# Modulated S5 scan, feed-forward and sixteen-head attention with final layer norm

A Trainium2 kernel in Tile, and a series of changes to it. Each change is traced through the code, then its result is given.

A first loop walks chunks of 512 rows through layer norm, an S5 scan, a feed-forward part and the key, query and value projections, with `due` lists that interleave neighbouring chunks and DRAM tiles that hold the results. A second loop counts steps `j`; each block of one head pair and 512 queries takes `NP = 8` steps, and its scores are begun `AHEAD = 15` steps early. The maximum over the keys is found before the exponentials, and finished rows go through `fetch`, `divide`, `project`, `moments`, `deviation` and `last_norm` at steps set by `after` and `closing`. The code runs under `tc.manual_schedule()`, so each engine takes its work in code order, while semaphores for data and slots are generated from the accesses. Slots are few: `o4` and `y` have two each, and the PSUM tags `pt` and `m` have one.

## The inputs

The reference program's inputs, by name, type and shape:

~~~text
x: float32 [2, 2048, 512]
cond_1024: float32 [2, 512]
L0_cond_Wm: float32 [512, 3072]
L0_cond_bm: float32 [3072]
L0_cond_Lam_re: float32 [128]
L0_cond_Lam_im: float32 [128]
L0_cond_B_re: float32 [128, 512]
L0_cond_B_im: float32 [128, 512]
L0_cond_C_re: float32 [512, 128]
L0_cond_C_im: float32 [512, 128]
L0_cond_D_diag: float32 [512]
L0_cond_log_step: float32 [128]
L0_cond_Wc: float32 [512, 1024]
L0_cond_bc: float32 [1024]
L0_cond_W1: float32 [512, 2048]
L0_cond_b1: float32 [2048]
L0_cond_W2: float32 [2048, 512]
L0_cond_b2: float32 [512]
L1_cond_ln_g: float32 [512]
L1_cond_ln_b: float32 [512]
L1_cond_Wg: float32 [512, 512]
L1_cond_bg: float32 [512]
L1_cond_Wb: float32 [512, 512]
L1_cond_bb: float32 [512]
L1_cond_Wqkv: float32 [1536, 512]
L1_cond_bqkv: float32 [1536]
L1_cond_Wp: float32 [512, 512]
L1_cond_bp: float32 [512]
L1_cond_W1: float32 [2048, 512]
L1_cond_b1: float32 [2048]
L1_cond_W2: float32 [512, 2048]
L1_cond_b2: float32 [512]
~~~

## The kernel

This version passes the check below. Parts that the changes do not touch are left out, as marked.

~~~python
from contextlib import ExitStack
import concourse.bass as bass
import concourse.tile as tile
from concourse import mybir
from concourse.masks import make_identity
from concourse._compat import with_exitstack
F32 = mybir.dt.float32
HALF = mybir.dt.float32r
I32 = mybir.dt.int32
AF = mybir.ActivationFunctionType
ALU = mybir.AluOpType
AX = mybir.AxisListType
PSUM = bass.MemoryType.PSUM
DRAM = bass.MemoryType.DRAM
P = 128
EPS = 1e-5
ROUND = 12582912.0
LOG2E = 1.4426950408889634
LN2_HI = 0.693359375
LN2_LO = -2.12194440e-4
TWO_OVER_PI = 0.6366197723675814
PIO2_1 = 1.5703125
PIO2_2 = 4.837512969970703125e-4
PIO2_3 = 7.54978995489188216e-8
N_MOD = 10
SHIFT_A, SCALE_A, GATE_A, SHIFT_F, SCALE_F, GATE_F, SCALE_C, SHIFT_C, GAMMA, BETA = range(N_MOD)
V_D, V_B1, V_B2, V_LNG, V_LNB, V_BQ, V_BK, V_BV, V_BP = 40, 44, 60, 64, 68, 72, 76, 80, 84
V_LRE, V_LIM, V_STEP = 88, 89, 90
N_VECS = 91
# ... lines 30 to 51 left out
):
    nc = tc.nc
    NB, L, D = x.shape
    KC = D // P
    CH = 512
    TT = CH // P
    NCH = L // CH
    FC = w1.shape[1] // P
    NH, HD = 16, 32
    NG = D // P
    NKT = L // P
    NQ = L // CH
    const = ctx.enter_context(tc.tile_pool(name="const", bufs=1))
    small = ctx.enter_context(tc.tile_pool(name="small", bufs=2))
    dpool = ctx.enter_context(tc.tile_pool(name="dpool", bufs=1, space=DRAM))
    vec = const.tile([P, N_VECS], F32, name="vec")
    nc.sync.dma_start(vec, vecs)
    cond = const.tile([P, KC, NB], F32, name="cond")
    nc.sync.dma_start(cond, condT.rearrange("(k p) b -> p k b", p=P))
    ident = const.tile([P, P], F32, name="ident")
    make_identity(nc, ident)
    cond_q = const.tile([P, KC, 32], F32, name="cond_q")
    nc.gpsimd.memset(cond_q, 0.0)
    nc.gpsimd.tensor_copy(cond_q[:, :, :NB], cond)
    four = const.tile([P, NB], F32, name="four")
    mod = const.tile([P, N_MOD, KC, NB], F32, name="mod")
    u_scale = const.tile([P, KC, NB], F32, name="u_scale")
    z_scale = const.tile([P, KC, NB], F32, name="z_scale")
    z_shift = const.tile([P, KC, NB], F32, name="z_shift")
    gate_b2 = const.tile([P, KC, NB], F32, name="gate_b2")
    r_scale = const.tile([P, KC, NB], F32, name="r_scale")
    r_shift = const.tile([P, KC, NB], F32, name="r_shift")
    s_scale = const.tile([P, KC, NB], F32, name="s_scale")
    s_shift = const.tile([P, KC, NB], F32, name="s_shift")
    x2 = [dpool.tile([L, D], F32, name=f"x2_{b}") for b in range(NB)]
    kd = [dpool.tile([2, D, L], F32, name=f"kd_{b}") for b in range(NB)]
    qd = [dpool.tile([2, D, L], F32, name=f"qd_{b}") for b in range(NB)]
    vd = [dpool.tile([L, D], F32, name=f"vd_{b}") for b in range(NB)]
    od = [dpool.tile([D, L], F32, name=f"od_{b}") for b in range(NB)]
    sd = [dpool.tile([NH, L], F32, name=f"sd_{b}") for b in range(NB)]
    invd = [dpool.tile([NH, L], F32, name=f"invd_{b}") for b in range(NB)]
    def per_feature(at):
        return vec[:, at : at + KC].unsqueeze(2).to_broadcast([P, KC, NB])
    def rsqrt(v, y, n):
        nc.vector.tensor_scalar(
            y.bitcast(I32), v.bitcast(I32), -0.5, float(0x5F3759DF), ALU.mult, ALU.add
        )
        for _ in range(3):
            a = small.tile([P, n], F32, name="rs_a", tag=f"rs_a{n}")
            nc.vector.tensor_mul(a, y, y)
            b = small.tile([P, n], F32, name="rs_b", tag=f"rs_b{n}")
            nc.vector.tensor_mul(b, a, v)
            c = small.tile([P, n], F32, name="rs_c", tag=f"rs_c{n}")
            nc.vector.tensor_scalar(c, b, -0.5, 1.5, ALU.mult, ALU.add)
            nc.vector.tensor_mul(y, y, c)
    def ln_stats(src, n, mean, rstd):
        mv = small.tile([P, n, 2], F32, name="ln_mv", tag=f"ln_mv{n}")
        for t in range(n):
            st = small.tile([P, 6], F32, name="ln_st", tag="ln_st", bufs=4)
            nc.vector.bn_stats(st, src[:, t, :])
            nc.vector.bn_aggr(mv[:, t, :], st)
        v = small.tile([P, n], F32, name="ln_v", tag=f"ln_v{n}")
        nc.vector.tensor_scalar(v, mv[:, :, 1], EPS, None, ALU.add)
        nc.vector.tensor_copy(mean, mv[:, :, 0])
        rsqrt(v, rstd, n)
    def normalise(dst, src, mean, rstd, t):
        nc.vector.tensor_scalar(
            dst, src, mean[:, t : t + 1], rstd[:, t : t + 1], ALU.subtract, ALU.mult
        )
    def to_features(dst, xn, scale, shift, b, k, psum, tag):
        pt = psum.tile([P, CH], F32, name="pt_tf", tag=tag)
        for t in range(TT):
            nc.tensor.transpose(pt[:, t * P : (t + 1) * P], xn[:, t, k * P : (k + 1) * P], ident)
        nc.scalar.activation(
            dst[:, k, :], pt, AF.Identity,
            bias=shift[:, k, b : b + 1], scale=scale[:, k, b : b + 1],
        )
    def halves(hi, lo, psum, bias):
        nc.scalar.activation(hi, psum, AF.Identity, bias=bias, scale=1.0)
        nc.vector.scalar_tensor_tensor(lo, psum, bias, hi.bitcast(F32), ALU.add, ALU.subtract)
    def along_rows(dst, cols, psum, tag):
        pt = psum.tile([P, CH], F32, name="pt_ar", tag=tag)
        for k in range(KC):
            nc.tensor.matmul(
                pt[:, k * P : (k + 1) * P], cols[k].to_broadcast([P, P]), ident,
                start=True, stop=True,
            )
        nc.scalar.copy(dst, pt)
    ctx.enter_context(tc.manual_schedule())
    early, late = ExitStack(), ExitStack()
    xnp = late.enter_context(tc.tile_pool(name="xnp", bufs=1))
    xlate = late.enter_context(tc.tile_pool(name="xlate", bufs=1))
    wlate = late.enter_context(tc.tile_pool(name="wlate", bufs=1))
    work1 = late.enter_context(tc.tile_pool(name="work", bufs=2))
    banks = [late.enter_context(tc.tile_pool(name="ps_a", bufs=1, space=PSUM))]
    banks.append(early.enter_context(tc.tile_pool(name="ps_b", bufs=1, space=PSUM)))
    ps1 = early.enter_context(tc.tile_pool(name="ps", bufs=2, space=PSUM, side="right"))
    xpool = early.enter_context(tc.tile_pool(name="xpool", bufs=1, side="right"))
    wts = early.enter_context(tc.tile_pool(name="wts", bufs=1, side="right"))
    s5c = early.enter_context(tc.tile_pool(name="s5c", bufs=1, side="right"))
    gates = early.enter_context(tc.tile_pool(name="gates", bufs=1, side="right"))
    feat = early.enter_context(tc.tile_pool(name="feat", bufs=1, side="right"))
    s5w = early.enter_context(tc.tile_pool(name="s5w", bufs=1, side="right"))
    class Banks:
        def tile(self, shape, dtype, name, tag=None):
            banks.append(banks.pop(0))
            return banks[-1].tile(shape, dtype, name=name, tag="ps")
# ... lines 159 to 162 left out
    def load_x(b, c):
        i = index[b, c] % 3
        xt[b, c] = (xlate if i == 1 else xpool).tile([P, TT, D], F32, name=f"x_{b}_{c}", tag=f"x{i}")
        nc.sync.dma_start(
            xt[b, c], x[b, c * CH : (c + 1) * CH, :].rearrange("(t p) d -> p t d", p=P)
        )
    sources = [(w_mod, 512 * i) for i in range(6)] + [(w_c, 0), (w_c, 512), (w_gT, 0), (w_bT, 0)]
    wms = {}
    def load_mod(m, pool, tag):
        src, at = sources[m]
        wms[m] = pool.tile([P, KC, D], F32, name=f"wm{m}", tag=tag)
        nc.sync.dma_start(wms[m], src[:, at : at + D].rearrange("(k p) f -> p k f", p=P))
    def modulate(pm, *ms, first=0):
        for i, m in enumerate(ms, first):
            w = wms.pop(m)
            pq = ps1.tile([P, D], F32, name="pq", tag="ph")
# ... lines 179 to 182 left out
            quarters = work1.tile([P, D], F32, name="quarters", tag="hid", bufs=3)
# ... lines 184 to 187 left out
    def modulated(pm, *ms):
        for i, m in enumerate(ms):
            at = slice(i * KC * NB, (i + 1) * KC * NB)
            nc.vector.tensor_tensor(
                mod[:, m], pm[:, at].rearrange("p (k b) -> p k b", b=NB), per_feature(4 * m), ALU.add
            )
# ... lines 194 to 196 left out
    br = s5w.tile([P, D], F32, name="br", tag="m2")
    bi = s5w.tile([P, D], F32, name="bi", tag="m3")
    c2_re = s5c.tile([P, D], F32, name="c2_re")
    c2_im = s5c.tile([P, D], F32, name="c2_im")
# ... lines 201 to 208 left out
    w1_sb = wts.tile([P, KC, FC * P], F32, name="w1_sb")
    w2_sb = wts.tile([P, FC, D], F32, name="w2_sb")
# ... lines 211 to 215 left out
    def col(name):
        return s5c.tile([P, 1], F32, name=name)
    def ts(dst, a, s1, s2, op0, op1=None):
        if op1 is None:
            nc.vector.tensor_scalar(dst, a, s1, None, op0)
        else:
            nc.vector.tensor_scalar(dst, a, s1, s2, op0, op1)
    def stt(dst, a, s, b, op0, op1):
        nc.vector.scalar_tensor_tensor(dst, a, s, b, op0, op1)
    def poly(dst, r, cs):
        ts(dst, r, cs[-1], None, ALU.mult)
        for c in reversed(cs[1:-1]):
            stt(dst, dst, c, r, ALU.add, ALU.mult)
        ts(dst, dst, cs[0], None, ALU.add)
    def exp_full(dst, a, n):
        q, k, r = col(f"{n}q"), col(f"{n}k"), col(f"{n}r")
        ts(q, a, 88.0, -87.0, ALU.min, ALU.max)
        ts(k, q, LOG2E, ROUND, ALU.mult, ALU.add)
        ts(k, k, ROUND, None, ALU.subtract)
        stt(r, k, -LN2_HI, q, ALU.mult, ALU.add)
        stt(r, k, -LN2_LO, r, ALU.mult, ALU.add)
        poly(dst, r, [1.0, 1.0, 1 / 2, 1 / 6, 1 / 24, 1 / 120, 1 / 720, 1 / 5040])
        e = s5c.tile([P, 1], I32, name=f"{n}e")
        ts(e, k, 127.0, 8388608.0, ALU.add, ALU.mult)
        nc.vector.tensor_mul(dst, dst, e.bitcast(F32))
# ... lines 241 to 267 left out
    t_re = s5c.tile([P, CH], F32, name="t_re")
    t_im = s5c.tile([P, CH], F32, name="t_im")
# ... lines 270 to 278 left out
    def phases():
        n = 1
        ta = s5w.tile([P, CH], F32, name="ta", tag="m0")
        tb = s5w.tile([P, CH], F32, name="tb", tag="m1")
        while n < CH:
            neg = s5c.tile([P, 1], F32, name="neg")
# ... lines 285 to 306 left out
    bT_re = s5c.tile([P, KC, P], F32, name="bT_re")
    bT_im = s5c.tile([P, KC, P], F32, name="bT_im")
    bb_re = s5w.tile([P, D], F32, name="bb_re", tag="m4")
    bb_im = s5w.tile([P, D], F32, name="bb_im", tag="m5")
# ... lines 311 to 317 left out
    def gate_row(b, name, cols):
        g = gates.tile([P, D], F32, name=f"{name}_{b}", tag=name)
        along_rows(g, [cols[:, k, b : b + 1] for k in range(KC)], ones, None)
        gate[b, name] = g
    def normalised(b, c):
        xc = xt[b, c]
        mean = small.tile([P, TT], F32, name="mean")
        rstd = small.tile([P, TT], F32, name="rstd")
        ln_stats(xc, TT, mean, rstd)
        xn = xnp.tile([P, TT, D], F32, name="xn")
        for t in range(TT):
            normalise(xn[:, t, :], xc[:, t, :], mean, rstd, t)
        xns[b, c] = xn
    def features(b, c, k, scale, shift, tag):
        if k == 0:
            fts[b, c] = (wlate if tag == "hT" else feat).tile([P, KC, CH], F32, name="fT", tag=tag)
        to_features(fts[b, c], xns[b, c], scale, shift, b, k, ones, None)
    def tag_of(b, c):
        return f"f{index[b, c] % 2}"
    def s5_features(b, c, k):
        features(b, c, k, u_scale, mod[:, SHIFT_A], tag_of(b, c))
    def s5_in(b, c):
        uT = fts.pop((b, c))
        bu = []
        for w in (bT_re, bT_im):
            pu = ones.tile([P, CH], F32, name="pu")
            for k in range(KC):
                nc.tensor.matmul(pu, w[:, k, :], uT[:, k, :], start=k == 0, stop=k == KC - 1)
            bu.append(pu)
        bus[b, c] = bu
    def s5_turn(b, c):
        bu = bus.pop((b, c))
        m = [s5w.tile([P, CH], F32, name=f"m{i}") for i in range(6)]
        nc.vector.tensor_mul(m[0], bu[0], t_re)
        nc.vector.tensor_mul(m[3], bu[0], t_im)
        nc.vector.tensor_mul(m[1], bu[1], t_im)
        nc.vector.tensor_mul(m[2], bu[1], t_re)
        nc.vector.tensor_add(m[0], m[0], m[1])
        nc.gpsimd.tensor_tensor(m[2], m[2], m[3], ALU.subtract)
        bus[b, c] = m
    def s5_scan(b, c):
# ... lines 359 to 370 left out
        for i, h in enumerate((h_re, h_im)):
            keep = small.tile([P, 1], F32, name=f"last{i}")
# ... lines 373 to 375 left out
    def s5_direct(b, c, tiles=range(TT)):
        xc, xn = xt[b, c], xns[b, c]
        for t in tiles:
            nc.gpsimd.tensor_tensor(xn[:, t, :], xn[:, t, :], gate[b, "r_scale"], ALU.mult)
            nc.gpsimd.tensor_tensor(xc[:, t, :], xc[:, t, :], gate[b, "r_shift"], ALU.add)
            nc.gpsimd.tensor_tensor(xc[:, t, :], xc[:, t, :], xn[:, t, :], ALU.add)
    def s5_out(b, c, t):
        xc = xt[b, c]
        h_re, h_im = hs[b, c]
        cols = slice(t * P, (t + 1) * P)
        pa = ones.tile([P, CH], F32, name="pa")
        nc.tensor.matmul(pa, h_re[:, cols], c2_re, start=True, stop=False)
        nc.tensor.matmul(pa, h_im[:, cols], c2_im, start=False, stop=True)
        g = work1.tile([P, D], F32, name="gated")
        nc.vector.tensor_mul(g, pa, gate[b, "gate_a"])
        nc.gpsimd.tensor_tensor(xc[:, t, :], xc[:, t, :], g, ALU.add)
    def ff_norm(b, c):
        normalised(b, c)
        for t in range(TT):
            nc.gpsimd.tensor_tensor(xt[b, c][:, t, :], xt[b, c][:, t, :], gate[b, "gb2"], ALU.add)
    def ff_features(b, c, k):
        features(b, c, k, z_scale, z_shift, tag_of(b, c))
    def ff_first(b, c, f):
        ph = ps1.tile([P, CH], F32, name="ph")
        for k in range(KC):
            nc.tensor.matmul(
                ph, w1_sb[:, k, f * P : (f + 1) * P], fts[b, c][:, k, :], start=k == 0, stop=k == KC - 1
            )
        hids[f] = work1.tile([P, CH], F32, name="hid", bufs=3)
        nc.scalar.activation(
            hids[f], ph, AF.Gelu_apprx_tanh, bias=vec[:, V_B1 + f : V_B1 + f + 1], scale=1.0
        )
    def ff_second(b, c, f):
        if f == 0:
            pos[b, c] = ps1.tile([P, TT, D], F32, name="po", bufs=1)
        hid = hids.pop(f)
        for t in range(TT):
            nc.tensor.matmul(
                pos[b, c][:, t, :], hid[:, t * P : (t + 1) * P], w2_sb[:, f, :],
                start=f == 0, stop=f == FC - 1,
            )
    def ff_out(b, c):
        xc, po = xt[b, c], pos.pop((b, c))
        for t in range(TT):
            g = work1.tile([P, D], F32, name="gated")
            nc.vector.tensor_mul(g, po[:, t, :], gate[b, "gate_f"])
            nc.gpsimd.tensor_tensor(xc[:, t, :], xc[:, t, :], g, ALU.add)
    def at_norm(b, c):
        normalised(b, c)
        xc = xt.pop((b, c))
        for t in range(TT):
            nc.gpsimd.tensor_tensor(xc[:, t, :], xc[:, t, :], bp_row, ALU.add)
        nc.sync.dma_start(x2[b][c * CH : (c + 1) * CH, :].rearrange("(t p) d -> p t d", p=P), xc)
    def at_features(b, c, k):
        features(b, c, k, s_scale, s_shift, "hT")
    def at_heads(b, c, i):
# ... lines 432 to 434 left out
        pk = ones.tile([P, CH], F32, name="pk")
# ... lines 436 to 439 left out
        hi = work1.tile([P, CH], HALF, name="hi")
        lo = work1.tile([P, CH], HALF, name="lo", bufs=1)
# ... lines 442 to 444 left out
    def at_values(b, c, t, beside_norm=False):
        pv = ones.tile([P, CH], F32, name="pv")
# ... lines 447 to 450 left out
        vt = work1.tile([P, D], F32, name="vt", tag="gated")
        if beside_norm:
            nc.scalar.copy(vt, pv)
            nc.gpsimd.tensor_tensor(vt, vt, bv_row, ALU.add)
        else:
            nc.vector.tensor_add(vt, pv, bv_row)
        nc.sync.dma_start(vd[b][c * CH + t * P : c * CH + (t + 1) * P, :], vt)
    def s5_gates(b):
        gate_row(b, "r_scale", r_scale)
        gate_row(b, "r_shift", r_shift)
        gate_row(b, "gate_a", mod[:, GATE_A])
    start = order[0]
    spare = ps1.tile([P, TT, D], F32, name="spare", tag="po", bufs=1)
    modulate(spare[:, 0], SHIFT_A, SCALE_A)
    for dst, src in ((bT_re, bb_re), (bT_im, bb_im)):
        pb = ones.tile([P, CH], F32, name="pb")
# ... lines 467 to 491 left out
    tmp = small.tile([P, KC, NB], F32, name="zs")
# ... lines 493 to 505 left out
    load_mod(9, wlate, "hT")
    load_x(*order[1])
    wkqv = []
    for name, src in (("wk", w_kT), ("wq", w_qT), ("wv", w_vT)):
        w = wlate.tile([P, KC, D], F32, name=name)
        nc.sync.dma_start(w, src.rearrange("(k p) f -> p k f", p=P))
        wkqv.append(w)
    wk, wq, wv = wkqv
    bv_row = wlate.tile([P, D], F32, name="bv_row")
    bp_row = wlate.tile([P, D], F32, name="bp_row")
    def rest_of_mod():
        pm = ones.tile([P, 2 * KC * NB], F32, name="pm")
        modulate(pm, GAMMA, BETA)
        modulated(pm, GAMMA, BETA)
        nc.vector.tensor_mul(s_scale, mod[:, GAMMA], per_feature(V_LNG))
        nc.vector.tensor_mul(s_shift, mod[:, GAMMA], per_feature(V_LNB))
        nc.vector.tensor_add(s_shift, s_shift, mod[:, BETA])
    def rows_of_biases():
        along_rows(bv_row, [vec[:, V_BV + k : V_BV + k + 1] for k in range(KC)], ones, None)
        along_rows(bp_row, [vec[:, V_BP + k : V_BP + k + 1] for k in range(KC)], ones, None)
    for i, now in enumerate(order):
        due = {(f, h): [] for f in range(FC + 1) for h in range(2)}
        ahead = order[i + 1] if i + 1 < len(order) else None
        behind = order[i - 1] if i else None
        def quarters_from(f, what, chunk):
            for k in range(KC):
                due[f + k // 2, k % 2].append((what, *chunk, k))
        if i == 0:
            due[1, 1].append((rest_of_mod,))
            due[2, 1].append((rows_of_biases,))
        if behind:
            due[0, 1].append((at_norm, *behind))
            quarters_from(2, at_features, behind)
            for j in range(2 * KC):
                due[4 + j, 1].append((at_heads, *behind, j))
            for t in range(TT):
                if ahead:
                    due[12 + t, 1].append((at_values, *behind, t))
        if ahead:
            if ahead[1] == 0:
                due[3, 0].append((s5_gates, ahead[0]))
                due[3, 1].append((gate_row, ahead[0], "gb2", gate_b2))
            due[3, 1].append((normalised, *ahead))
            quarters_from(5, s5_features, ahead)
            due[7, 1].append((s5_in, *ahead))
            due[7, 1].append((s5_turn, *ahead))
            due[8, 1].append((s5_scan, *ahead))
            due[8, 1].append((s5_direct, *ahead))
            quarters_from(10, s5_out, ahead)
            due[12, 0].append((ff_norm, *ahead))
            quarters_from(14, ff_features, ahead)
        if i + 2 < len(order):
            due[3, 1].append((load_x, *order[i + 2]))
        def run_due(at):
            for what, *args in due[at]:
                what(*args)
# ... lines 562 to 569 left out
        if ahead and ahead[0] != now[0]:
            gate_row(ahead[0], "gate_f", mod[:, GATE_F])
    early.close()
    banks.pop(1 if banks[0].name == "ps_a" else 0)
    left = []
    for chunk in order[-2:]:
        for t in range(TT):
            left.append((at_values, *chunk, t, chunk != order[-1]))
    for j in range(2 * KC):
        left.insert(TT + j, (at_heads, *order[-1], j))
    for k in range(KC):
        left.insert(TT + k, (at_features, *order[-1], k))
    NX = 10
    NY = NKT - NX
    YW = NY * P // 2
    kpools = [ctx.enter_context(tc.tile_pool(name="kpool0", bufs=2, side="right"))]
    qpool = ctx.enter_context(tc.tile_pool(name="qpool", bufs=4, side="right"))
    ring = ctx.enter_context(tc.tile_pool(name="ring", bufs=21, side="right"))
    rows_r = ctx.enter_context(tc.tile_pool(name="rows_r", bufs=2, side="right"))
    ps = ctx.enter_context(tc.tile_pool(name="ps2", bufs=1, space=PSUM, side="right"))
    dsum = ctx.enter_context(tc.tile_pool(name="dsum", bufs=3, space=DRAM))
    ISQ = 1.0 / float(D) ** 0.5
    NPAIR = NH // 2
# ... lines 593 to 597 left out
    for n, (b, p, _) in enumerate(blocks):
        if (b, p) not in pairs:
            pairs.append((b, p))
            opens.append(n)
    pair_of = [pairs.index((b, p)) for b, p, _ in blocks]
    kst, qst, shifts, runs, tops = {}, {}, {}, {}, {}
    kept, probs, outs, ends = {}, {}, {}, {}
    def load_k(i):
        b, p = pairs[i]
        for e in range(2):
            f = slice(HD * (2 * p + e), HD * (2 * p + e + 1))
            ks = kpools[i % 2].tile([P, L], HALF, name="ks")
            for r in range(4):
                nc.sync.dma_start(ks[32 * r : 32 * r + 32, :].bitcast(F32), kd[b][r % 2, f, :])
            kst[i, e] = ks
    def load_q(n):
        b, p, c = blocks[n]
        qs = qpool.tile([P, 2, CH], HALF, name="qs")
        for e in range(2):
            f = slice(HD * (2 * p + e), HD * (2 * p + e + 1))
            for i in range(4):
                at = slice(32 * i, 32 * i + 32)
                nc.sync.dma_start(qs[at, e, :].bitcast(F32), qd[b][i // 2, f, c * CH : (c + 1) * CH])
        qst[n] = qs
    def load_v(i):
        b, p = pairs[i]
        for e in range(2):
            f = slice(HD * (2 * p + e), HD * (2 * p + e + 1))
            nc.sync.dma_start(vst[i % 2][:, :, 2 * e, :], vd[b][:, f].rearrange("(t p) d -> p t d", p=P))
    def raw_scores(n, kt):
        s = ps.tile([P, 2, CH], F32, name="s", bufs=2)
        for e in range(2):
            nc.tensor.matmul(
                s[:, e, :], kst[pair_of[n], e][:, kt * P : (kt + 1) * P], qst[n][:, e, :],
                start=True, stop=True,
            )
        return s
    def keep(n, kt):
        s = raw_scores(n, kt)
        x = ring.tile([P, 2, CH], F32, name="x")
        nc.scalar.copy(x, s)
        kept[n, kt] = x
        if kt == 1:
            runs[n] = rows_r.tile([P, 2, CH], F32, name="run")
        if kt > 0:
            nc.vector.tensor_tensor(runs[n], s, kept[n, 0] if kt == 1 else runs[n], ALU.max)
    def across(n, e, t):
        if (e, t) == (0, 0):
            tops[n] = small.tile([P, 2 * TT, 2], F32, name="top", bufs=3)
        m = ps.tile([P, 2, CH], F32, name="m")
        for i in range(2):
            k = NX * P + i * YW
            nc.tensor.matmul(
                m[:, i, :YW], qst[n][:, e, t * P : (t + 1) * P], kst[pair_of[n], e][:, k : k + YW],
                start=True, stop=True,
            )
        j = e * TT + t
        nc.vector.tensor_reduce(tops[n][:, j, 0:1], m[:, :, :YW], AX.XY, ALU.max, negate=True)
    def turn_run(n, e):
        pt = ps.tile([P, TT, P], F32, name="pt_run", tag="pt")
        for t in range(TT):
            nc.tensor.transpose(pt[:, t, :], runs[n][:, e, t * P : (t + 1) * P], ident)
        nc.vector.tensor_reduce(tops[n][:, e * TT : (e + 1) * TT, 1], pt, AX.X, ALU.max, negate=True)
        if e == 1:
            neg = small.tile([P, 2 * TT], F32, name="neg", bufs=3)
            nc.vector.tensor_reduce(neg, tops[n], AX.X, ALU.min)
            tops[n] = neg
            runs.pop(n)
    def spread(n):
        pt = ps.tile([P, CH], F32, name="pt_neg", tag="pt")
        nc.tensor.transpose(pt[: 2 * TT, :P], tops.pop(n), ident)
        row = small.tile([2 * TT, P], F32, name="neg_row")
        nc.scalar.copy(row, pt[: 2 * TT, :P])
        flat = dsum.tile([1, 2 * CH], F32, name="flat")
        nc.sync.dma_start(flat.rearrange("o (t p) -> (o t) p", p=P), row)
        shift = rows.tile([P, 2, CH], F32, name="shift")
        nc.sync.dma_start(shift.rearrange("p e q -> p (e q)"), flat.to_broadcast([P, 2 * CH]))
        shifts[n] = shift
    def take_off(n, kt):
        x = kept[n, kt]
        nc.gpsimd.tensor_tensor(x, x, shifts[n], ALU.add)
    def make(n, kt):
        s = raw_scores(n, kt)
        x = ppool.tile([P, 2, CH], F32, name="pT")
        nc.vector.tensor_tensor(x, s, shifts[n], ALU.add)
        kept[n, kt] = x
    def exponentials(n, kt):
        x = kept.pop((n, kt))
        nc.scalar.activation(x, x, AF.Exp)
        probs[n, kt] = x
    def weighted(n, kt, first, final):
        if first:
            outs[n] = ps_o.tile([P, CH], F32, name="o")
        x = probs.pop((n, kt))
        v = vst[pair_of[n] % 2]
        for e in range(2):
# ... lines 694 to 697 left out
        if final:
            b, p, c = blocks[n]
            raw = work.tile([P, CH], F32, name="raw")
            nc.scalar.copy(raw, outs.pop(n))
            cols = slice(c * CH, (c + 1) * CH)
            for e in range(2):
                j = 2 * p + e
                nc.sync.dma_start(sd[b][j : j + 1, cols], raw[32 + 32 * e : 33 + 32 * e, :])
            for e in range(2):
                j = 2 * p + e
                if n == len(blocks) - 1:
                    dst = ends["o"][1][64 + HD * e : 64 + HD * e + HD, 1, :]
                else:
                    dst = od[b][HD * j : HD * j + HD, cols]
                nc.sync.dma_start(dst, raw[96 * e : 96 * e + 32, :])
    held, ending = {}, {}
    def last_rows(b):
        g_row = rows.tile([P, D], F32, name="g_row", bufs=1)
        along_rows(g_row, [s_scale[:, k, b : b + 1] for k in range(KC)], ps, "pt")
        t_row = rows.tile([P, D], F32, name="t_row", bufs=1)
        along_rows(t_row, [s_shift[:, k, b : b + 1] for k in range(KC)], ps, "pt")
        ending[b] = g_row, t_row
    def fetch_sums(b, c, heads=slice(0, NH), width=64):
        src = sd[b][heads, c * CH : (c + 1) * CH].rearrange("h (s i) -> h s i", i=width)
        sm = small.tile([P, 64], F32, name="sm")
        rows_used = src.shape[0] * src.shape[1]
        nc.sync.dma_start(sm[:rows_used, :width], src)
        held[b, c, "sm"] = sm[:rows_used, :width]
    def invert(b, c, heads=slice(0, NH), width=64):
        sm = held.pop((b, c, "sm"))
        nc.vector.reciprocal(sm, sm)
        nc.sync.dma_start(invd[b][heads, c * CH : (c + 1) * CH].rearrange("h (s i) -> h s i", i=width), sm)
    def fetch(b, qt):
        at = slice(qt * P, (qt + 1) * P)
        o4 = work.tile([P, NG, P], F32, name="o4")
        nc.sync.dma_start(o4, od[b][:, at].rearrange("(g r) q -> r g q", r=P))
        by = work.tile([P, NG, P], F32, name="by")
        heads = invd[b][:, at].rearrange("(g j) q -> j g q", j=4)
# ... lines 736 to 739 left out
        xr = work.tile([P, D], F32, name="xr", bufs=3)
        nc.sync.dma_start(xr, x2[b][at, :])
        held[b, qt] = o4, by, xr
    def divide(b, qt):
        o4, by, xr = held[b, qt]
        nc.gpsimd.tensor_tensor(o4, o4, by, ALU.mult)
        held[b, qt] = o4, xr
    def project(b, qt, groups=tuple(range(NG))):
        o4, h, *py = held[b, qt]
        if py:
            py = py[0]
        elif len(groups) == NG:
            py = ps.tile([P, 2, CH], F32, name="py2", tag="m")[:, 0, :]
        else:
            py = ps.tile([P, CH], F32, name="py", tag="pt")
        for g in groups:
            nc.tensor.matmul(py, o4[:, g, :], wp[:, g, :], start=g == 0, stop=g == NG - 1)
        held[b, qt] = o4, h, py
    def moments(b, qt):
        o4, h, py = held[b, qt]
        nc.vector.tensor_add(h, py, h)
        st = small.tile([P, 6], F32, name="st3")
        nc.vector.bn_stats(st, h)
        mv = small.tile([P, 2], F32, name="mv3", bufs=4)
        nc.vector.bn_aggr(mv, st)
        ht = h
        if b != LB:
            ht = o4.rearrange("p g q -> p (g q)")
            nc.gpsimd.tensor_tensor(ht, h, ending[b][1], ALU.add)
        held[b, qt] = h, ht, mv
    def deviation(b, qt, part):
        h, ht, mv, *w = held[b, qt]
        if part == 0:
            dev = ps.tile([P, 3], F32, name="dev", tag="pt")
            half = small.tile([P, 1], F32, name="half3")
            y = small.tile([P, 1], F32, name="scale3", bufs=3)
            v = dev[:, 0:1]
            nc.vector.tensor_scalar(v, mv[:, 1:2], EPS, None, ALU.add)
            nc.vector.tensor_scalar(half, v, -0.5, None, ALU.mult)
            nc.vector.tensor_scalar(
                y.bitcast(I32), v.bitcast(I32), -0.5, float(0x5F3759DF), ALU.mult, ALU.add
            )
        else:
            dev, half, y = w
        c = dev[:, 1:2]
        for _ in range(1 + part):
            nc.vector.tensor_scalar(c, y, y, half, ALU.mult, ALU.mult)
            nc.vector.scalar_tensor_tensor(y, c, 1.5, y, ALU.add, ALU.mult)
        if part == 0:
            held[b, qt] = h, ht, mv, dev, half, y
        else:
            shift = small.tile([P, 1], F32, name="shift3", bufs=3)
            nc.vector.tensor_scalar(c, mv[:, 0:1], y, None, ALU.mult)
            nc.vector.tensor_scalar(shift, c, -1.0, None, ALU.mult)
            held[b, qt] = h, ht, y, shift
    def last_norm(b, qt):
        h, ht, scale, shift = held.pop((b, qt))
        y = work.tile([P, D], F32, name="y")
        nc.scalar.activation(y, h, AF.Identity, bias=shift, scale=scale)
        if b == LB:
            nc.gpsimd.tensor_tensor(h, h, ending[b][1], ALU.add)
        nc.gpsimd.tensor_tensor(y, y, ending[b][0], ALU.mult)
        nc.gpsimd.tensor_tensor(y, y, ht, ALU.add)
        nc.sync.dma_start(out[b, qt * P : (qt + 1) * P, :], y)
    LB, LC = NB - 1, NQ - 1
    def spare(name):
        return ring.tile([P, 2, CH], F32, name=name, tag="x")
    def end_fetch():
        cols = slice(LC * CH, (LC + 1) * CH)
        ends["o"] = [spare("o01"), spare("o23")]
        ends["by"] = [spare("by01"), spare("by23")]
        ends["h"] = [spare("h01"), spare("h23")]
        for g in range(NG - 1):
            nc.sync.dma_start(ends["o"][g // 2][:, g % 2, :], od[LB][g * P : g * P + P, cols])
            end_divisors(range(4 * g, 4 * g + 4))
        for t in range(TT):
            at = slice((LC * TT + t) * P, (LC * TT + t + 1) * P)
            nc.sync.dma_start(ends["h"][t // 2][:, t % 2, :], x2[LB][at, :])
    def end_fetch_more():
        cols = slice(LC * CH, (LC + 1) * CH)
        nc.sync.dma_start(ends["o"][1][: P // 2, 1, :], od[LB][D - P : D - P // 2, cols])
    def end_divisors(heads):
        cols = slice(LC * CH, (LC + 1) * CH)
        for j in heads:
            at = slice(HD * (j % 4), HD * (j % 4) + HD)
            nc.sync.dma_start(
                ends["by"][j // 8][at, j // 4 % 2, :], invd[LB][j : j + 1, cols].to_broadcast([HD, CH])
            )
    def end_divide(g):
        o, by = ends["o"][g // 2][:, g % 2, :], ends["by"][g // 2][:, g % 2, :]
        nc.gpsimd.tensor_tensor(o, o, by, ALU.mult)
    def end_project(groups):
        if "py" not in ends:
            ends["py"] = [ps.tile([P, 2, CH], F32, name="py4", tag="s", bufs=2) for _ in range(2)]
        for t in range(TT):
            for g in groups:
                nc.tensor.matmul(
                    ends["py"][t // 2][:, t % 2, :], ends["o"][g // 2][:, g % 2, t * P : (t + 1) * P],
                    wp[:, g, :], start=g == 0, stop=g == NG - 1,
                )
    def end_last():
        late = slice(NH - 4, NH)
        fetch_sums(LB, LC, late, 32)
        invert(LB, LC, late, 32)
        end_divisors(range(NH - 4, NH))
        o, by = ends["o"][1][:, 1, :], ends["by"][1][:, 1, :]
        nc.vector.tensor_tensor(o, o, by, ALU.mult)
        end_project([NG - 1])
        g_row, t_row = ending[LB]
        mv = small.tile([P, TT, 2], F32, name="mv4")
        for t in range(TT):
            h, py = ends["h"][t // 2][:, t % 2, :], ends["py"][t // 2][:, t % 2, :]
            nc.vector.tensor_add(h, py, h)
            st = small.tile([P, 6], F32, name="st3")
            nc.vector.bn_stats(st, h)
            nc.vector.bn_aggr(mv[:, t, :], st)
        v = small.tile([P, TT], F32, name="v4")
        scale = small.tile([P, TT], F32, name="scale4")
        shift = small.tile([P, TT], F32, name="shift4")
        nc.vector.tensor_scalar(v, mv[:, :, 1], EPS, None, ALU.add)
        rsqrt(v, scale, TT)
        nc.vector.scalar_tensor_tensor(shift, mv[:, :, 0], -1.0, scale, ALU.mult, ALU.mult)
        for t in range(TT):
            qt = LC * TT + t
            h = ends["h"][t // 2][:, t % 2, :]
            y = ends["o"][t // 2][:, t % 2, :]
            nc.scalar.activation(y, h, AF.Identity, bias=shift[:, t : t + 1], scale=scale[:, t : t + 1])
            nc.gpsimd.tensor_tensor(h, h, t_row, ALU.add)
            nc.vector.tensor_tensor(y, y, g_row, ALU.mult)
            nc.vector.tensor_tensor(y, y, h, ALU.add)
            nc.sync.dma_start(out[LB, qt * P : (qt + 1) * P, :], y)
    AHEAD = 15
    NP = 8
    twice = (3, 7)
    keeps, m = [], 0
    for i in range(NP):
        w = 2 if i in twice else 1
        keeps.append(list(range(m, m + w)))
        m += w
    uses, kx, ky = [], 0, NX
    for i in range(NP):
        if (i + AHEAD) % NP in twice:
            uses.append([kx, kx + 1])
            kx += 2
        else:
            uses.append([kx, ky])
            kx += 1
            ky += 1
    assert m == NX and kx == NX and ky == NKT
    due = {}
    def after(j, what, *args):
        due.setdefault(j, []).append((what, args))
    def closing(j, what, *args):
        due.setdefault(j + 0.5, []).append((what, args))
    N = len(blocks)
    FIRST = -AHEAD - 8
    OPEN = -4
    for i, n in enumerate(opens):
        free = NP * (max(m for m in range(N) if pair_of[m] == i - 2) + 1) if i > 1 else FIRST
        after(max(free, NP * n - AHEAD - 7) if i > 1 else max(FIRST, NP * n - AHEAD - 7), load_k, i)
        after(max(OPEN + 2, NP * n - 9), load_v, i)
    for n in range(N):
        after(max(FIRST + 1 + n, NP * n - AHEAD - 6), load_q, n)
        after(NP * n - AHEAD + NP + 1, turn_run, n, 0)
        after(NP * n - AHEAD + NP + 3, turn_run, n, 1)
        after(NP * n - AHEAD + NP + 4, spread, n)
    for b in range(NB):
        for c in range(NQ):
            j = NP * (blocks.index((b, NPAIR - 1, c)) + 1) + 1
            if (b, c) == (LB, LC):
                most = slice(0, NH - 4)
                j = NP * (N - 1) - 2
                after(j - 3, fetch_sums, b, c, most)
                after(j - 1, invert, b, c, most)
                after(j + 1, end_fetch)
                after(NP * (N - 1) + 3, end_fetch_more)
                for g in range(NG - 1):
                    after(j + 5 + g, end_divide, g)
                after(NP * N + 2, end_project, list(range(NG - 1)))
                after(NP * N + 20, end_last)
                continue
            after(j, fetch_sums, b, c)
            after(j + 2, invert, b, c)
            if c == 0:
                after(j + 2, last_rows, b) if b == LB else after(NP * (NPAIR * NQ * (b + 1) + 2), last_rows, b)
            for t in range(TT):
                qt = c * TT + t
                if b == LB:
                    k = j + 3 + 2 * t
                    after(k + 3, project, b, qt)
                    after(k + 3, moments, b, qt)
                else:
                    k = NP * (NPAIR * NQ * (b + 1) + 2 + 3 * qt // 2) + 3
                    for g in range(NG):
                        after(k + 3 + g, project, b, qt, (g,))
                    closing(k + 6, moments, b, qt)
                last = k + 3 if b == LB else k + 6
                after(k, fetch, b, qt)
                after(k + 2, divide, b, qt)
                closing(last + 1, deviation, b, qt, 0)
                closing(last + (1 if b == LB else 2), deviation, b, qt, 1)
                after(last + (3 if b == LB else 4), last_norm, b, qt)
    def run_due(j):
        for what, args in due.pop(j, ()):
            what(*args)
    def block_at(j):
        n, i = divmod(j, NP)
        return (n, i) if 0 <= n < N else (None, i)
    for j in range(FIRST, NP * N + 2):
        if j == OPEN:
            assert not left
            late.close()
            fixed = ctx.enter_context(tc.tile_pool(name="fixed", bufs=1))
            kpools.append(ctx.enter_context(tc.tile_pool(name="kpool1", bufs=2)))
            ppool = ctx.enter_context(tc.tile_pool(name="ppool", bufs=2))
            rows = ctx.enter_context(tc.tile_pool(name="rows", bufs=2))
            work = ctx.enter_context(tc.tile_pool(name="work2", bufs=2))
            ps_o = ctx.enter_context(tc.tile_pool(name="ps_o", bufs=1, space=PSUM))
            vst = [fixed.tile([P, NKT, 3, HD], F32, name=f"v{i}") for i in range(2)]
            for v in vst:
                nc.gpsimd.memset(v[:, :, 1, :], 1.0)
            wp = fixed.tile([P, KC, D], F32, name="wp")
        if j == 2:
            nc.sync.dma_start(wp, w_pT.rearrange("(k p) f -> p k f", p=P))
        if j == NP:
            nc.gpsimd.tensor_scalar(wp, wp, ISQ, None, ALU.mult)
        run_due(j)
        n, i = block_at(j + AHEAD)
        todo = list(keeps[i]) if n is not None else []
        now, k = block_at(j)
        if now is not None and uses[k][1] >= NX:
# ... lines 971 to 975 left out
        for kt in todo:
            keep(n, kt)
        if j == -AHEAD - 1:
            at_norm(*order[-1])
            pieces = TT
        elif -AHEAD <= j < -AHEAD + 2:
            pieces = 2
        elif j >= -AHEAD + 2:
            pieces = -(-len(left) // (OPEN - j)) if j < OPEN else 0
        else:
            pieces = 0
        for _ in range(pieces):
            what, *args = left.pop(0)
            what(*args)
        if now is not None:
# ... lines 991 to 998 left out
        if n is not None:
            for h, kt in enumerate(uses[i]):
                weighted(n, kt, i == 0 and h == 0, i == NP - 1 and h == 1)
    for j in sorted(due):
        run_due(j)
def kernel(**inputs):
# ... lines 1005 to 1009 left out
    def cols(v):
        return v.reshape(-1, P).T
# ... lines 1012 to 1042 left out
    args = [
        nc.dram_tensor(k, v.shape, mybir.dt.from_np(v.dtype), kind="ExternalInput").ap()
        for k, v in feeds.items()
    ]
    args.append(nc.dram_tensor("out_0", a["x"].shape, F32, kind="ExternalOutput").ap())
# ... lines 1048 to 1051 left out
~~~

## The check

Each version is built for the chip and then run in the instruction-level simulator with its race detector on. The run must end, and the outputs must be finite and agree with the reference within bounds. A version can fail by a data race (a PSUM bank conflict among them), a semaphore race, a deadlock, NaN or inf, wrong values, a read of memory that it has not written, or a refusal by the build. The simulator fills memory that was never written with NaN and refuses most reads of bytes that still belong to an earlier tile. Tile gives a tile its slot at its first write; tiles of one tag take their slots in the order in which the code first writes them, while other ready work may be reordered; a deadlock over slots is found when the kernel is built.

## Change 1, to the kernel above

~~~diff
--- before.py
+++ after.py
@@ -762,10 +762,8 @@
         nc.vector.bn_stats(st, h)
         mv = small.tile([P, 2], F32, name="mv3", bufs=4)
         nc.vector.bn_aggr(mv, st)
-        ht = h
-        if b != LB:
-            ht = o4.rearrange("p g q -> p (g q)")
-            nc.gpsimd.tensor_tensor(ht, h, ending[b][1], ALU.add)
+        ht = o4.rearrange("p g q -> p (g q)")
+        nc.gpsimd.tensor_tensor(ht, h, ending[b][1], ALU.add)
         held[b, qt] = h, ht, mv
     def deviation(b, qt, part):
         h, ht, mv, *w = held[b, qt]
@@ -796,8 +794,6 @@
         h, ht, scale, shift = held.pop((b, qt))
         y = work.tile([P, D], F32, name="y")
         nc.scalar.activation(y, h, AF.Identity, bias=shift, scale=scale)
-        if b == LB:
-            nc.gpsimd.tensor_tensor(h, h, ending[b][1], ALU.add)
         nc.gpsimd.tensor_tensor(y, y, ending[b][0], ALU.mult)
         nc.gpsimd.tensor_tensor(y, y, ht, ALU.add)
         nc.sync.dma_start(out[b, qt * P : (qt + 1) * P, :], y)
@@ -938,7 +934,7 @@
                 after(k + 2, divide, b, qt)
                 closing(last + 1, deviation, b, qt, 0)
                 closing(last + (1 if b == LB else 2), deviation, b, qt, 1)
-                after(last + (3 if b == LB else 4), last_norm, b, qt)
+                after(last + 4, last_norm, b, qt)
     def run_due(j):
         for what, args in due.pop(j, ()):
             what(*args)
~~~

For the last batch, the sum with `t_row` moves from `last_norm`, where it was made in `h`, into `moments`, where it is written over `o4`, and `last_norm` runs one step later. Two things are to be checked: whether each `o4` slot is released before `fetch` and `divide` of the tile two later depend on it, and whether `ending[LB]` is set before `moments` reads it.

Tag `o4` has two slots, since `work` is the pool `work2` with `bufs=2`. For `LB`, `k = j + 3 + 2 * t`; `fetch` stands at k, `divide` at k + 2, `moments` at k + 3 and, with `last = k + 3`, `last_norm` now at k + 7. `ht` is now a view of `o4`, so its last reader is `nc.gpsimd.tensor_tensor(y, y, ht, ALU.add)` in `last_norm`.

Let K be the k of t = 0. `fetch` of t = 2 comes at K + 4, while t = 0 and t = 1 hold both slots. Its DMA waits for the add of t = 0, coded at K + 7. `divide` of t = 2, coded at K + 6, also runs on GpSimd and waits for that DMA. Under `tc.manual_schedule()` GpSimd takes its work in code order, so the add stands behind `divide`. The DMA waits for the add, the add for `divide`, and `divide` for the DMA.

`ending[LB]` is set by `last_rows` at j + 2, ahead of the first `moments` at j + 6. The circle over `o4` stops the build.

Verdict: it deadlocks.

Result: the version deadlocked.

~~~text
DeadlockException: Deadlock detected!
Tile o4_19951 (needed by I-19952, InstDMACopy from kernel.py::733) is waiting for a slot of tag 'o4' (without tag= or offset=, a tile's tag is its name) of pool 'work2' (bufs=2); all of that tag's slots are held by o4_19822, o4_19885.
If the tiles on a line above must be live at the same time, raise bufs= for their tag or give some of them another tag.
  line 1044, in kernel: with tile.TileContext(nc) as tc:
~~~

## Change 2, to the kernel above

~~~diff
--- before.py
+++ after.py
@@ -574,7 +574,7 @@
     left = []
     for chunk in order[-2:]:
         for t in range(TT):
-            left.append((at_values, *chunk, t, chunk != order[-1]))
+            left.append((at_values, *chunk, t))
     for j in range(2 * KC):
         left.insert(TT + j, (at_heads, *order[-1], j))
     for k in range(KC):
@@ -762,11 +762,10 @@
         nc.vector.bn_stats(st, h)
         mv = small.tile([P, 2], F32, name="mv3", bufs=4)
         nc.vector.bn_aggr(mv, st)
-        ht = h
-        if b != LB:
-            ht = o4.rearrange("p g q -> p (g q)")
-            nc.gpsimd.tensor_tensor(ht, h, ending[b][1], ALU.add)
-        held[b, qt] = h, ht, mv
+        held[b, qt] = h, o4.rearrange("p g q -> p (g q)"), mv
+    def add_t(b, qt):
+        h, ht, *_ = held[b, qt]
+        nc.gpsimd.tensor_tensor(ht, h, ending[b][1], ALU.add)
     def deviation(b, qt, part):
         h, ht, mv, *w = held[b, qt]
         if part == 0:
@@ -793,10 +792,14 @@
             nc.vector.tensor_scalar(shift, c, -1.0, None, ALU.mult)
             held[b, qt] = h, ht, y, shift
     def last_norm(b, qt):
-        h, ht, scale, shift = held.pop((b, qt))
+        h, ht, scale, shift = held[b, qt]
         y = work.tile([P, D], F32, name="y")
         nc.scalar.activation(y, h, AF.Identity, bias=shift, scale=scale)
+        held[b, qt] = h, ht, y
+    def close(b, qt):
+        h, ht, y = held.pop((b, qt))
         if b == LB:
+            ht = h
             nc.gpsimd.tensor_tensor(h, h, ending[b][1], ALU.add)
         nc.gpsimd.tensor_tensor(y, y, ending[b][0], ALU.mult)
         nc.gpsimd.tensor_tensor(y, y, ht, ALU.add)
@@ -939,6 +942,9 @@
                 closing(last + 1, deviation, b, qt, 0)
                 closing(last + (1 if b == LB else 2), deviation, b, qt, 1)
                 after(last + (3 if b == LB else 4), last_norm, b, qt)
+                after(last + (3 if b == LB else 5), close, b, qt)
+                if b != LB:
+                    after(last + 2, add_t, b, qt)
     def run_due(j):
         for what, args in due.pop(j, ()):
             what(*args)
~~~

The `t_row` add of `moments` becomes `add_t`, the end of `last_norm` becomes `close`, both with their own steps, and the leftover `at_values` calls all add `bv_row` on the vector engine. Two things are to be checked: whether `held[b, qt]` has the entries each function unpacks at its step, and whether `pv` is read and its bank released without a wait cycle behind `at_norm`.

For the other batches `last` is k + 6. `moments` at k + 6.5 leaves three entries; `deviation` part 0 at k + 7.5 leaves six; `add_t` at k + 8 takes `h, ht, *_` and stores nothing; part 1 at k + 8.5 leaves four; `last_norm` at k + 10 unpacks four and leaves three; `close` at k + 11 pops three. `add_t` writes `o4` after the last `project` group at k + 6, and the tile two later is fetched 24 steps on. For `LB`, `last_norm` and `close` share step k + 6 in that order with the same counts, and `close` uses `h`, so `o4` is last read at k + 3, before the next claim at k + 4.

The `banks.pop` line leaves `ps_a` with one slot. In step -16 `at_norm(*order[-1])` precedes four `at_values` of `order[-2]`. Its vector work needs `xt`, `small` tiles and `xn`, whose earlier readers are transposes coded in the first loop. Nothing there needs `pv`, so `nc.vector.tensor_add(vt, pv, bv_row)` gets its turn and each `pv` frees the slot for the next.

Verdict: it passes the check.

Result: the version passed the check.

## Change 3, to the kernel above

~~~diff
--- before.py
+++ after.py
@@ -932,7 +932,6 @@
                     k = NP * (NPAIR * NQ * (b + 1) + 2 + 3 * qt // 2) + 3
                     for g in range(NG):
                         after(k + 3 + g, project, b, qt, (g,))
-                    closing(k + 6, moments, b, qt)
                 last = k + 3 if b == LB else k + 6
                 after(k, fetch, b, qt)
                 after(k + 2, divide, b, qt)
~~~

The scheduled call of `moments` is removed for every batch other than `LB`, while `project`, `deviation` and `last_norm` keep their steps. Two things are to be checked: whether `held[b, qt]` holds `h`, `ht` and `mv` when `deviation` unpacks it, and whether `py` has had its last read before `dev` is first written in the same `pt` slot.

`project` stores `held[b, qt] = o4, h, py`, and only `moments` replaced that by `h, ht, mv`. The line `h, ht, mv, *w = held[b, qt]` still unpacks three entries without an error: `o4` becomes `h`, the residual becomes `ht`, and `py` becomes `mv`. Part 0 then reads `mv[:, 1:2]` and part 1 reads `mv[:, 0:1]`, both out of `py`.

The `assert` fixes 16 key tiles, so `NQ` is 4 and, for b = 0 and qt = 0, k = 8 * 34 + 3 = 275. `py` takes the single `pt` slot at step 278; the two parts of `deviation` stand at 282.5 and 283.5. `turn_run(36, 0)` stands at 8 * 36 - 6 = 282 and writes `pt_run`, also tag `pt`. `pt_run` waits for `py`. `py` waits for its readers in `deviation`. The first of them writes `dev`, tag `pt` again, which comes after `pt_run` in the order of the tag. The circle is closed with one slot.

A second fault is that `last_norm` would normalise `o4` in place of the projected rows; the build stops before any value is computed.

Verdict: it deadlocks.

Result: the version deadlocked.

~~~text
DeadlockException: Deadlock detected!
Tile pt_run_13547 (needed by I-13548, InstMatmult from kernel.py::659) is waiting for a slot of tag 'pt' of pool 'ps2' (bufs=1); all of that tag's slots are held by py_13443.
If the tiles on a line above must be live at the same time, raise bufs= for their tag or give some of them another tag.
  line 1047, in kernel: with tile.TileContext(nc) as tc:
~~~

## Change 4, to the kernel above

~~~diff
--- before.py
+++ after.py
@@ -896,8 +896,8 @@
     OPEN = -4
     for i, n in enumerate(opens):
         free = NP * (max(m for m in range(N) if pair_of[m] == i - 2) + 1) if i > 1 else FIRST
-        after(max(free, NP * n - AHEAD - 7) if i > 1 else max(FIRST, NP * n - AHEAD - 7), load_k, i)
-        after(max(OPEN + 2, NP * n - 9), load_v, i)
+        after(max(free, NP * n - AHEAD - 12), load_k, i)
+        after(max(OPEN, NP * n - 9), load_v, i)
     for n in range(N):
         after(max(FIRST + 1 + n, NP * n - AHEAD - 6), load_q, n)
         after(NP * n - AHEAD + NP + 1, turn_run, n, 0)
~~~

The `load_k` calls may be scheduled up to five steps sooner under one formula, and the earliest `load_v` moves from `OPEN + 2` to `OPEN`. Two things are to be checked: whether `kpools[i % 2]` exists and the `ks` tiles of pair `i - 2` have had their last reads when `load_k` runs, and whether `vst` exists and `vd` is fully written when `load_v` runs at `OPEN`.

`kpools` begins with `kpool0`; `kpool1` is appended in step `OPEN = -4`, ahead of `run_due(j)`. Pair 0 now loads at max(-23, -27) = -23 from `kpool0`, and no piece of `left` is popped before step -16, so `kd` is the same at -23 as at -22. Pair 1 stood at 8 * `opens[1]` - 22, which needs `opens[1]` of 3 or more for `kpools[1]` to exist; the new step 8 * `opens[1]` - 27 is then -3 or later. From pair 2 on, `free` still bounds the step. `block_at(j)` hands out block m up to step 8m + 7, and `free` is 8 times one past the last block of pair i - 2, so every read of its two `ks` tiles is coded earlier.

Only pair 0's `load_v` moves, from -2 to -4; later pairs stand at 15 or more. `vst` is created in the `OPEN` branch before `run_due(j)`. The 20 entries of `left` run out in step -5, as `assert not left` confirms, so every DMA into `vd` is coded earlier. `vd` is a `dpool` tile, so `load_v` waits for those writes to complete.

Verdict: it passes the check.

Result: the version passed the check.

## Change 5, on top of change 2

~~~diff
--- before.py
+++ after.py
@@ -574,7 +574,7 @@
     left = []
     for chunk in order[-2:]:
         for t in range(TT):
-            left.append((at_values, *chunk, t))
+            left.append((at_values, *chunk, t, chunk != order[-1]))
     for j in range(2 * KC):
         left.insert(TT + j, (at_heads, *order[-1], j))
     for k in range(KC):
@@ -935,7 +935,6 @@
                     k = NP * (NPAIR * NQ * (b + 1) + 2 + 3 * qt // 2) + 3
                     for g in range(NG):
                         after(k + 3 + g, project, b, qt, (g,))
-                    closing(k + 6, moments, b, qt)
                 last = k + 3 if b == LB else k + 6
                 after(k, fetch, b, qt)
                 after(k + 2, divide, b, qt)
~~~

The leftover `at_values` calls again pass `chunk != order[-1]`, and the scheduled call of `moments` is removed for every batch other than `LB`. Two things are to be checked: whether `held[b, qt]` holds `h`, `ht` and `mv` when `deviation` and `add_t` unpack it, and whether `py` has had its last read before `dev` is first written in the same `pt` slot.

`project` ends with `held[b, qt] = o4, h, py`. In the version it starts from, `moments` at k + 6.5 turned this into `h`, the view of `o4`, and `mv`. Without that call the three entries still unpack, shifted by one place: `deviation` takes `o4` as `h`, the residual as `ht` and `py` as `mv`, and `add_t` would write its sum over the residual. No line raises an error, but `py` is now read only by `deviation`, through `mv[:, 1:2]` and `mv[:, 0:1]`.

Tag `pt` of `ps2` has one slot. With b = 0 and qt = 0, k is 8 * (32 + 2) + 3 = 275, so `py` is first written at 278 and `deviation` is keyed 282.5 and 283.5. At 282, `turn_run(36, 0)` transposes into `pt_run`, the next `pt` tile. Its write waits until `py` is released; that needs the `deviation` reads; the first of these writes `dev`, the `pt` tile after `pt_run`. So `pt_run` waits for `py`, `py` for `dev`, and `dev` for `pt_run`.

The shifted entries would also give wrong rows, but this deadlock is found while the kernel is built.

Verdict: it deadlocks.

Result: the version deadlocked.

~~~text
DeadlockException: Deadlock detected!
Tile pt_run_13547 (needed by I-13548, InstMatmult from kernel.py::659) is waiting for a slot of tag 'pt' of pool 'ps2' (bufs=1); all of that tag's slots are held by py_13443.
If the tiles on a line above must be live at the same time, raise bufs= for their tag or give some of them another tag.
  line 1053, in kernel: with tile.TileContext(nc) as tc:
~~~
